# A change to a kernel

A Trainium2 kernel in raw Bass. Each change is traced through the code before it is run; then its result is given, and at the end why.

## The inputs

From the reference program:

~~~python
kernel_name = 'mk_cond_resid_d2_seqx_r8_72fc25'
_drawn_inputs = setup_inputs
def setup_inputs(seed: int=0):
    np.random.seed(seed)
    _w = jnp.asarray
    def _rec_inputs():
        import jax
        import jax.numpy as jnp
        _rk = jax.random.key(seed)
        x = -0.000125 + 0.9999 * jax.random.normal(jax.random.fold_in(_rk, 1), (64, 32, 512), jnp.float32)
        _lenS = 32 - jax.random.randint(jax.random.fold_in(_rk, 7), (64,), 0, max(1, 32 // 4) + 1, jnp.int32)
        _lenS2 = 32 - jax.random.randint(jax.random.fold_in(_rk, 8), (64,), 0, max(1, 32 // 4) + 1, jnp.int32)
        condB_codebook = -0.0625 + 0.715345 * jax.random.normal(jax.random.fold_in(_rk, 11), (64,), jnp.float32)
        itok_B_0_15 = jax.random.randint(jax.random.fold_in(_rk, 12), (64,), 0, 16, jnp.int32)
        return (x, condB_codebook, itok_B_0_15)
    x, condB_codebook, itok_B_0_15 = _rec_inputs()
    def _L0_cond_setup():
        import jax, jax.numpy as jnp
        import numpy as np
        GROUP = 128
        LORA_ALPHA = 32.0
        LORA_RANK = 64
        key = jax.random.key(seed)
        k1, k2, k3, k4 = jax.random.split(key, 4)
        O, I = (512, 512)
        x = jax.random.normal(k1, (4, 256, I), dtype=jnp.float32)
        weight = jax.random.normal(k2, (O, I), dtype=jnp.float32) * 0.02
        wg = weight.reshape(O, I // GROUP, GROUP)
        scale_log = jnp.log(jnp.clip(jnp.max(jnp.abs(wg), axis=2, keepdims=True), 1e-05))
        codebook = jnp.array([-1.0, -0.25, 0.0, 1.0], dtype=jnp.float32)
        lora_A = jax.random.normal(k3, (LORA_RANK, I), dtype=jnp.float32) * 0.02
        lora_B = jax.random.normal(k4, (O, LORA_RANK), dtype=jnp.float32) * 0.02
        return {'x': x, 'weight': weight, 'scale_log': scale_log, 'codebook': codebook, 'lora_A': lora_A, 'lora_B': lora_B}
    _L0_cond_all = _L0_cond_setup()
    _L0_cond_in = {k: v for k, v in _L0_cond_all.items() if k in ('weight', 'scale_log', 'lora_A', 'lora_B')}
    del _L0_cond_all
    def _L1_cond_setup():
        import jax, jax.numpy as jnp
        import numpy as np
        MAX_LORAS = 16
        IN, OUT = (512, 512)
        B, S = (8, 256)
        key = jax.random.key(seed)
        k1, k2, k3 = jax.random.split(key, 3)
        x = jax.random.normal(k1, (B, S, IN), dtype=jnp.float32)
        adapter_ids = jax.random.randint(k2, (B,), 0, MAX_LORAS)
        weight = jax.random.normal(k3, (MAX_LORAS, OUT, IN), dtype=jnp.float32) * 0.02
        return {'x': x, 'adapter_ids': adapter_ids, 'weight': weight}
    _L1_cond_all = _L1_cond_setup()
    _L1_cond_in = {k: v for k, v in _L1_cond_all.items() if k in ('weight',)}
    del _L1_cond_all
    return {'x': x, 'condB_codebook': condB_codebook, 'itok_B_0_15': itok_B_0_15, 'L0_cond_weight': _L0_cond_in['weight'], 'L0_cond_scale_log': _L0_cond_in['scale_log'], 'L0_cond_lora_A': _L0_cond_in['lora_A'], 'L0_cond_lora_B': _L0_cond_in['lora_B'], 'L1_cond_weight': _L1_cond_in['weight']}
def setup_inputs(seed=0):
    import zlib
    import numpy as np
    out = dict(_drawn_inputs(seed))
    spreads = {}
    factors = {}
    for name, (base, spread) in spreads.items():
        noise = np.random.default_rng([zlib.crc32(name.encode()), seed]).standard_normal(out[name].shape)
        drawn = base * np.exp(spread * noise) if base else spread * noise
        out[name] = jnp.asarray(drawn.astype(out[name].dtype))
    for name, factor in factors.items():
        out[name] = (out[name] * factor).astype(out[name].dtype)
    return out
~~~

## The kernel

This version passes the check below. Parts that the changes do not touch are left out, as marked.

~~~python
from contextlib import ExitStack
import concourse.bass as bass
from concourse import mybir
F32 = mybir.dt.float32
F32R = mybir.dt.float32r
I32 = mybir.dt.int32
U8 = mybir.dt.uint8
ALU = mybir.AluOpType
ACT = mybir.ActivationFunctionType
AX = mybir.AxisListType.X
P = 128
B = 64
S = 32
D = 512
K = D // P
NA = 16
RANK = 64
NC = 64
LEVELS = 6
TB = P // S
MAX_TILES = NA + (B - NA) // TB
CHUNKS = 4
CB = B // CHUNKS
BLK = K * S
ROW = K * D
RAW = 3
RING = 6
FIRST = 2
ON_DVE = (2, 3, 4)
ON_POOL = tuple(a for a in range(NA) if a not in ON_DVE)
YB = 4
TAIL_ON_POOL = (1, 2)
KEEP = 8
BIG = 3.0e38
def adapter_mlp(nc, x, codebook, ids, w0, scales, lora_a, lora_bt, w1, out):
    ctx = ExitStack()
    with ctx:
        def sb(name, shape, dt=F32):
            return ctx.enter_context(nc.sbuf_tensor(name, shape, dt))
        def sem(name):
            return ctx.enter_context(nc.semaphore(name))
# ... lines 42 to 47 left out
        scale_log = sb("scale_log", [P, K, K])
# ... lines 49 to 53 left out
        assert K == YB
        la, lb = y[0:RANK, 1, :], y[0:RANK, 2, :]
        masks = sb("masks", [P, 2, D], U8)
        w0_hi = sb("w0_hi", [P, 2, D], F32R)
        w0_lo = sb("w0_lo", [P, 2, D], F32R)
        tile_hi = sb("tile_hi", [P, 2, D], F32R)
        tile_lo = sb("tile_lo", [P, 2, D], F32R)
        ident = sb("ident", [P, P])
        cbk = sb("cbk", [P, NC])
        cb = sb("cb", [P, NC])
# ... lines 64 to 66 left out
        lower = sb("lower", [P, NC])
        key = sb("key", [P, NC])
        key2 = sb("key2", [P, NC])
        scratch = sb("scratch", [B, NA * B])
        hit = quant[:, K - 1, :].rearrange("p (r n) -> p r n", r=KEEP)
        steps = sb("steps", [P, NC])
        step_cb = sb("step_cb", [P, NC])
        more_mask = masks[:, 0, :]
        found = sb("found", [P, KEEP])
# ... lines 76 to 78 left out
        is_adapter = sb("is_adapter", [B, NA])
        n_steps = sb("n_steps", [P, 1])
        n_steps_i = sb("n_steps_i", [P, 1], I32)
        id_row_i = sb("id_row_i", [B, B], I32)
        id_col_i = sb("id_col_i", [B, 1], I32)
        id_row = sb("id_row", [B, B])
        id_col = sb("id_col", [B, 1])
        key_row = sb("key_row", [B, B])
        key_col = sb("key_col", [B, 1])
        smaller = sb("smaller", [B, 2, B])
        pos_less = sb("pos_less", [B, 2])
        rank = sb("rank", [B, 1])
        is_id = scratch[0:B, :].rearrange("p (a b) -> p a b", a=NA)
        count = sb("count", [B, NA])
        filled = scratch[0:B, 0:NA * NA].rearrange("p (a b) -> p a b", a=NA)
        tiles = sb("tiles", [B, NA])
        tile_end = sb("tile_end", [B, 2, NA])
        tile_beg = sb("tile_beg", [B, NA])
        beg_of = sb("beg_of", [B, NA])
        beg_b = sb("beg_b", [B, 1])
        slot = sb("slot", [B, 1])
        before = scratch[0:1, 0:MAX_TILES * NA].rearrange("p (t a) -> p t a", a=NA)
        adapter = sb("adapter", [1, MAX_TILES])
        adapter_part = scratch[0:1, 512:512 + 3 * MAX_TILES].rearrange("p (n t) -> p n t", n=3)
        assert MAX_TILES * NA <= 512
        tile_i = sb("tile_i", [1, MAX_TILES, 2], I32)
        end_i = sb("end_i", [1, NA], I32)
        pairs_f = sb("pairs_f", [1, 1])
        pairs_i = sb("pairs_i", [1, 1], I32)
        batch_i = sb("batch_i", [1, MAX_TILES * TB], I32)
        i_row = sb("i_row", [P, NC])
        i_col = sb("i_col", [P, 1])
        i_col_b = sb("i_col_b", [P, 1])
        i_slot = sb("i_slot", [B, MAX_TILES * TB])
        at_slot = i_slot
        i_tile = sb("i_tile", [1, MAX_TILES])
        i_tiles4 = sb("i_tiles4", [B, NA])
        ps0 = ctx.enter_context(nc.psum_tensor("ps0", [P, CHUNKS, D], F32))
        ps_y = ps0
        assert CHUNKS == YB
        ps_d = ctx.enter_context(nc.psum_tensor("ps_d", [P, 2, D], F32))
        ps_w = ctx.enter_context(nc.psum_tensor("ps_w", [P, D], F32))
        ps_v = ctx.enter_context(nc.psum_tensor("ps_v", [P, D], F32))
        val_ps = ps_v[:, 0:KEEP]
        batch_ps = ps_d[0:1, 0, 0:MAX_TILES * TB]
        ids_in, cb_in, lora_in = (sem(n) for n in ("ids_in", "cb_in", "lora_in"))
        w0_in = [sem(f"w0_in{i}") for i in range(2)]
        slog_in = sem("slog_in")
        x_in = [sem(f"x_in{c}") for c in range(CHUNKS)]
        raw_in = [sem(f"raw_in{r}") for r in range(RAW)]
        consts = sem("consts")
        pool_step = sem("pool_step")
        ident_ready = sem("ident_ready")
        dve_step = sem("dve_step")
        slots_ready = sem("slots_ready")
        slots_ps = sem("slots_ps")
        tables_ready = sem("tables_ready")
        batches_ready = sem("batches_ready")
# ... lines 137 to 154 left out
        split_pool = sem("split_pool")
        split_dve = sem("split_dve")
        tile_hi_ready = sem("tile_hi_ready")
        tile_ready = sem("tile_ready")
        tiles_done = sem("tiles_done")
# ... lines 160 to 163 left out
        def ring_slot(a):
            at = a % RING * 2 * ROW
            return pairs[:, at:at + ROW], pairs[:, at + ROW:at + 2 * ROW]
        def wait_for(eng, a, on_pool, on_dve):
            if a in ON_POOL:
                eng.wait_ge(on_pool, ON_POOL.index(a) + 1)
            else:
                eng.wait_ge(on_dve, ON_DVE.index(a) + 1)
        def add_eye(engine, a):
            r = raw[:, a % RAW, :]
            d = bass.AP(r.tensor, r.offset, [list(r.ap[0]), [D + P, K], [1, P]])
            eye = ident[:, :].rearrange("p (o n) -> p o n", o=1).broadcast_to([P, K, P])
            return engine.tensor_tensor(d, d, eye, ALU.add)
        def w_low(engine, a):
            hi, lo = ring_slot(a)
            return engine.tensor_tensor(lo, raw[:, a % RAW, :], hi.bitcast(F32), ALU.subtract)
        def load_values(eng, at, least, most):
            return nc.values_load_multi_w_load_instructions(at, engines=[eng.engine], min_val=least, max_val=most)[1]
        def load_batches(eng, i):
            found = load_values(eng, batch_i[0:1, bass.ds(i * (2 * TB), 2 * TB)], 0, B)
            return found[:TB], found[TB:]
        block = ctx.enter_context(nc.Block())
        @block.sync
        def _(sp):
            w0_blocks = w0.rearrange("(m p) n -> p m n", p=P)
            sp.dma_start(w0_sb[:, 0, :], w0_blocks[:, 0, :]).then_inc(w0_in[0], 16)
            sp.dma_start(scale_log[:, :, :], scales).then_inc(slog_in, 16)
            for c in range(CHUNKS):
                sp.dma_start(x1[:, c * ROW:(c + 1) * ROW].rearrange("p (q n) -> p q n", n=BLK),
                             x[c * CB:(c + 1) * CB].rearrange("q p n -> p q n")).then_inc(x_in[c], 16)
                if c == 0:
                    sp.dma_start(w0_sb[:, 1:, :], w0_blocks[:, 1:, :]).then_inc(w0_in[1], 16)
            sp.sem_inc(y_free, 2)
            for h in range(2):
                sp.sem_inc(stored[h], 1)
            sp.wait_ge(tables_ready, 1)
            sp.wait_ge(batches_ready, 1)
            pairs_n = sp.value_load(pairs_i[0:1, 0:1], min_val=B // TB // 2, max_val=MAX_TILES // 2)
            with sp.Fori(0, pairs_n) as i:
                to = load_batches(sp, i)
                for h in range(2):
                    t = 2 * i + h
                    sp.wait_ge(stored[h], i * (16 * TB) + 1)
                    sp.sem_inc(y_free, 1)
                    sp.wait_ge(y_ready, t + (YB + 1))
                    rows = y[:, bass.ds(t % YB, 1), :].rearrange("p o n -> p (o n)")
                    for j, b in enumerate(to[h]):
                        sp.dma_start(out[bass.ds(b % B, 1)].rearrange("b s n -> (b s) n"), rows[S * j:S * j + S, :],
                                     cond=b < B).then_inc(stored[h], 16)
            for h in range(2):
                sp.wait_ge(stored[h], pairs_n * (16 * TB) + 1)
            sp.sem_inc(all_stored, 1)
        @block.gpsimd
        def _(pool):
            g = nc.gpsimd
            made = [0]
            def link(ins):
                made[0] += 1
                ins.then_inc(pool_step, 1)
                pool.wait_ge(pool_step, made[0])
            def iota(t, pattern, cm=0, base=0):
                g.iota(t, pattern=pattern, base=base, channel_multiplier=cm,
                       allow_small_or_imprecise_dtypes=True).then_inc(consts, 1)
            pool.dma_start(id_row_i[:, :], ids.rearrange("(a n) -> a n", a=1).broadcast_to([B, B])).then_inc(ids_in, 16)
            pool.dma_start(id_col_i[:, :], ids.rearrange("(n a) -> n a", a=1)).then_inc(ids_in, 16)
            link(g.memset(ident[:, :], 0.0))
            g.affine_select(out=ident[:, :], in_=ident[:, :], compare_op=ALU.not_equal, fill=1.0, base=0,
                            pattern=[[-1, P]], channel_multiplier=1).then_inc(ident_ready, 1)
            g.memset(x1[:, B * BLK:], 0.0).then_inc(consts, 1)
            iota(i_row[:, :], [[1, NC]])
            iota(i_col[:, :], [[0, 1]], cm=1)
            iota(i_col_b[:, :], [[0, 1]], cm=1, base=-B)
            iota(i_slot[:, :], [[1, MAX_TILES * TB]])
            iota(i_tile[:, :], [[1, MAX_TILES]])
            iota(i_tiles4[:, :], [[TB, NA]])
            pool.wait_ge(consts, 7)
            pool.wait_ge(ident_ready, 1)
            def x_low(c):
                hi, lo = ring_slot(FIRST + c)
                pool.wait_ge(x_hi_ready, c + 1)
                g.tensor_tensor(lo, x1[:, c * ROW:(c + 1) * ROW], hi.bitcast(F32), ALU.subtract).then_inc(x_ready, 1)
            def tail(m):
                q, n = quant[:, m, :], norm[:, m, :]
                pool.wait_ge(quant_ready, TAIL_ON_POOL.index(m) + 1)
                link(g.tensor_tensor(q, q, n, ALU.subtract))
                link(g.tensor_tensor(q, q, n, ALU.add))
                for k in range(K):
                    cols = q[:, k * P:(k + 1) * P]
                    last = g.tensor_scalar(cols, cols, scale[:, m, k:k + 1], None, ALU.mult)
                link(last)
                g.tensor_tensor(q, q, delta[:, m, :], ALU.add).then_inc(weff_pool, 1)
            def compare(to, a, b, op):
                link(g.tensor_tensor(to, a, b, ALU.subtract))
                link(g.tensor_scalar(to, to, 0.0, None, op))
            def total(to, of, n):
                while n > 2:
                    n //= 2
                    link(g.tensor_tensor(of[:, :, 0:n], of[:, :, 0:n], of[:, :, n:2 * n], ALU.add))
                link(g.tensor_tensor(to.rearrange("p (r o) -> p r o", o=1), of[:, :, 0:1], of[:, :, 1:2], ALU.add))
            def tables():
                pool.wait_ge(ids_in, 32)
                g.tensor_copy(id_row[:, :], id_row_i[:, :])
                link(g.tensor_copy(id_col[:, :], id_col_i[:, :]))
                g.tensor_scalar(key_row[:, :], id_row[:, :], float(B), None, ALU.mult)
                link(g.tensor_scalar(key_col[:, :], id_col[:, :], float(B), None, ALU.mult))
                g.tensor_tensor(key_row[:, :], key_row[:, :], i_row[0:B, :], ALU.add)
                link(g.tensor_tensor(key_col[:, :], key_col[:, :], i_col[0:B, :], ALU.add))
                g.tensor_scalar(smaller[:, 0, :], key_row[:, :], key_col[:, 0:1], None, ALU.is_lt)
                g.tensor_scalar(smaller[:, 1, :], id_row[:, :], id_col[:, 0:1], None, ALU.is_lt)
                compare(is_id[:, :, :],
                        id_row[:, :].rearrange("p (o n) -> p o n", o=1).broadcast_to([B, NA, B]),
                        i_row[0:B, 0:NA].rearrange("p (n o) -> p n o", o=1).broadcast_to([B, NA, B]),
                        ALU.is_equal)
                total(pos_less[:, :], smaller[:, :, :], B)
                total(count[:, :], is_id[:, :, :], B)
                g.tensor_tensor(rank[:, :], pos_less[:, 0:1], pos_less[:, 1:2], ALU.subtract)
                compare(filled[:, :, :],
                        count[:, :].rearrange("p (n o) -> p n o", o=1).broadcast_to([B, NA, NA]),
                        i_tiles4[:, :].rearrange("p (o n) -> p o n", o=1).broadcast_to([B, NA, NA]),
                        ALU.is_gt)
                total(tiles[:, :], filled[:, :, :], NA)
                assert NA == 16
                src = tiles[:, :]
                for n, d in enumerate((1, 2, 4, 8)):
# ... lines 288 to 290 left out
                    src = dst
                ends = src
                g.tensor_scalar(end_i[:, 0:NA - 1], ends[0:1, 0:NA - 1], 1.0, None, ALU.add)
                g.tensor_scalar(is_adapter[:, :], i_row[0:B, 0:NA], id_col[:, 0:1], None, ALU.is_equal)
                link(g.tensor_tensor(tile_beg[:, :], ends, tiles[:, :], ALU.subtract))
                link(g.tensor_tensor(beg_of[:, :], is_adapter[:, :], tile_beg[:, :], ALU.mult))
                total(beg_b[:, :], beg_of[:, :].rearrange("p (o n) -> p o n", o=1), NA)
                link(g.tensor_scalar(beg_b[:, :], beg_b[:, :], float(TB), None, ALU.mult))
                link(g.tensor_tensor(slot[:, :], beg_b[:, :], rank[:, :], ALU.add))
                g.tensor_scalar(at_slot[:, :], i_slot[:, :], slot[:, 0:1], None, ALU.is_equal).then_inc(slots_ready, 1)
                compare(before, ends[0:1, :].rearrange("p (o n) -> p o n", o=1).broadcast_to([1, MAX_TILES, NA]),
                        i_tile[:, :].rearrange("p (t o) -> p t o", o=1).broadcast_to([1, MAX_TILES, NA]),
# ... lines 303 to 312 left out
                link(g.tensor_tensor(part[:, 2, :], part[:, 2, :], adapter[:, :], ALU.add))
                link(g.tensor_scalar(adapter[:, :], adapter[:, :], float(2 * RING), -float(RING), ALU.is_ge, ALU.mult))
                link(g.tensor_tensor(part[:, 2, :], part[:, 2, :], adapter[:, :], ALU.add))
                g.tensor_copy(tile_i[:, :, 0], part[:, 0, :])
                g.tensor_scalar(tile_i[:, :, 1], part[:, 2, :], float(2 * ROW), None, ALU.mult)
                ODD = 16
                link(g.tensor_scalar(odd[:, :], i_tile[:, 0:ODD], 2.0, 1.0, ALU.mult, ALU.add))
                compare(odd[:, :], odd[:, :], ends[0:1, NA - 1:NA].broadcast_to([1, ODD]), ALU.is_le)
# ... lines 321 to 323 left out
            def eye(a):
                pool.wait_ge(raw_in[a % RAW], 16 * (a // RAW + 1))
                add_eye(g, a).then_inc(eye_pool, 1)
            def split(a):
                pool.wait_ge(w_hi_ready, a + 1)
                w_low(g, a).then_inc(split_pool, 1)
            tables()
            for c in range(CHUNKS):
                x_low(c)
            pool.wait_ge(delta_ready, K)
            for m in TAIL_ON_POOL:
                tail(m)
            eye(0)
            eye(1)
            split(0)
            split(1)
            rest = [a for a in ON_POOL if a > 1]
            eye(rest[0])
# ... lines 342 to 346 left out
        def _(act):
            activation = nc.scalar.activation
            act.dma_start(cbk[:, :], codebook.rearrange("(a n) -> a n", a=1).broadcast_to([P, NC])).then_inc(cb_in, 16)
            act.dma_start(la, lora_a).then_inc(lora_in, 16)
            act.dma_start(lb, lora_bt).then_inc(lora_in, 16)
            def load_w(a):
                if a >= RAW:
                    wait_for(act, a - RAW, split_pool, split_dve)
                act.dma_start(raw[:, a % RAW, :], w1[a]).then_inc(raw_in[a % RAW], 16)
            def delta_out(m):
                act.wait_ge(delta_ps, m + 1)
                activation(delta[:, m, :], ps_d[:, m % 2, :], ACT.Copy, scale=0.5).then_inc(delta_ready, 1)
            def normalise(m):
                act.wait_ge(sum_ready, m + 1)
                for k in range(K):
                    cols = norm[:, m, k * P:(k + 1) * P]
                    last = activation(cols, cols, ACT.Copy, scale=inv_scale[:, m, k:k + 1])
                last.then_inc(norm_ready, 1)
            def x_high(c):
                act.wait_ge(x_in[c], 16)
                activation(ring_slot(FIRST + c)[0], x1[:, c * ROW:(c + 1) * ROW], ACT.Copy).then_inc(x_hi_ready, 1)
            def w0_high(m):
                act.wait_ge(turned_ready, m + 1)
                if m >= 2:
                    act.wait_ge(l0_done, CHUNKS * (m - 1))
                activation(w0_hi[:, m % 2, :], ps_w[:, :], ACT.Copy).then_inc(w0_hi_ready, 1)
            def x1_out(m, c):
                to = x1[:, bass.ds(c * ROW, ROW)].rearrange("p (q k s) -> p q k s", k=K, s=S)[:, :, m, :]
                activation(to, ps0[:, bass.ds(c, 1), :].rearrange("p c (q s) -> p (c q) s", s=S),
                           ACT.Copy).then_inc(x1_ready, 1)
            def x1_block(m):
                with act.Fori(0, CHUNKS) as c:
                    act.wait_ge(l0_done, c + (CHUNKS * m + 1))
                    x1_out(m, c)
            def w_high(a):
                wait_for(act, a, eye_pool, eye_dve)
                activation(ring_slot(a)[0], raw[:, a % RAW, :], ACT.Copy).then_inc(w_hi_ready, 1)
            def result(t1):
                act.wait_ge(tiles_done, t1 + 2)
                act.wait_ge(y_free, t1)
                at = bass.ds((t1 + (YB - 1)) % YB, 1)
                activation(y[:, at, :], ps_y[:, at, :], ACT.Copy).then_inc(y_ready, 1)
            act.wait_ge(slog_in, 16)
            activation(inv_scale[:, :, :], scale_log[:, :, :], ACT.Exp, scale=-1.0).then_inc(scale_ready, 1)
            activation(scale[:, :, :], scale_log[:, :, :], ACT.Exp).then_inc(scale_ready, 1)
            act.wait_ge(scale_ready, 2)
            delta_out(0)
            normalise(0)
            delta_out(1)
            normalise(1)
            delta_out(2)
# ... lines 398 to 406 left out
            w0_high(1)
            x1_block(1)
            w0_high(2)
            x1_block(2)
            w_high(0)
            w_high(1)
            w0_high(3)
            for c in range(CHUNKS):
                act.wait_ge(l0_done, CHUNKS * (K - 1) + c + 1)
                x1_out(K - 1, c)
                load_w(c + RAW)
                if c < CHUNKS - 1:
                    w_high(FIRST + c)
            act.wait_ge(tables_ready, 1)
            act.sem_inc(y_ready, YB)
            begin = 1
            w_high(RING - 1)
# ... lines 424 to 434 left out
        def _(dve):
            made = [0]
            def link(ins):
                made[0] += 1
                ins.then_inc(dve_step, 1)
                dve.wait_ge(dve_step, made[0])
# ... lines 441 to 471 left out
            def all_hits(at):
                settle(v.tensor_tensor(hit[:, :, :], key[:, :].rearrange("p (o n) -> p o n", o=1).broadcast_to([P, KEEP, NC]),
                                       at.rearrange("p (r o) -> p r o", o=1).broadcast_to([P, KEEP, NC]), ALU.is_equal))
                settle(v.tensor_tensor(hit[:, :, :], hit[:, :, :],
                                       cb[:, :].rearrange("p (o n) -> p o n", o=1).broadcast_to([P, KEEP, NC]), ALU.mult))
            def settle(ins):
                dve.drain()
# ... lines 479 to 489 left out
            def add_delta(m):
                dve.wait_ge(delta_ready, m + 1)
                if m <= 1:
                    dve.wait_ge(w0_in[m], 16)
                v.tensor_tensor(norm[:, m, :], delta[:, m, :], w0_sb[:, m, :], ALU.add).then_inc(sum_ready, 1)
            def first_step(m):
                dve.wait_ge(norm_ready, m + 1)
                v.tensor_copy(quant[:, m, :], cb[:, NC - 1:NC].broadcast_to([P, D]))
                link(v.tensor_scalar(masks[:, 0, :], norm[:, m, :], steps[:, 0:1], None, ALU.is_le))
            def kept_steps(m, begin, end):
                for r in range(begin, end):
                    last = v.copy_predicated(quant[:, m, :], masks[:, r % 2, :], val_ps[:, r:r + 1].broadcast_to([P, D]))
                    if r + 1 < KEEP:
                        last = v.tensor_scalar(masks[:, (r + 1) % 2, :], norm[:, m, :], steps[:, r + 1:r + 2], None,
                                               ALU.is_le)
                    link(last)
            def further_steps(m):
                with dve.If(steps_n > KEEP):
                    with dve.Fori(KEEP, NC) as r:
                        v.tensor_copy(one_step[:, 0:1], steps[:, bass.ds(r, 1)])
                        settle(v.tensor_copy(one_step[:, 1:2], step_cb[:, bass.ds(r, 1)]))
                        settle(v.tensor_scalar(more_mask, norm[:, m, :], one_step[:, 0:1], None, ALU.is_le))
                        settle(v.copy_predicated(quant[:, m, :], more_mask, one_step[:, 1:2].broadcast_to([P, D])))
            def tail(m):
                q, n = quant[:, m, :], norm[:, m, :]
                if m in TAIL_ON_POOL:
                    v.nop().then_inc(quant_ready, 1)
                    return
                link(v.tensor_tensor(q, q, n, ALU.subtract))
                link(v.tensor_tensor(q, q, n, ALU.add))
                for k in range(K):
                    cols = q[:, k * P:(k + 1) * P]
                    last = v.scalar_tensor_tensor(cols, cols, scale[:, m, k:k + 1], delta[:, m, k * P:(k + 1) * P],
                                                  ALU.mult, ALU.add)
                last.then_inc(weff_dve, 1)
            def w0_low(m):
                dve.wait_ge(w0_hi_ready, m + 1)
                if m >= 2:
                    dve.wait_ge(l0_done, CHUNKS * (m - 1))
                v.tensor_tensor(w0_lo[:, m % 2, :], ps_w[:, :], w0_hi[:, m % 2, :].bitcast(F32),
                                ALU.subtract).then_inc(w0_ready, 1)
# ... lines 531 to 548 left out
            def eye(a):
                dve.wait_ge(raw_in[a % RAW], 16 * (a // RAW + 1))
                add_eye(v, a).then_inc(eye_dve, 1)
            eye(ON_DVE[0])
            w0_low(K - 1)
            dve.wait_ge(slots_ps, 1)
            v.tensor_scalar(batch_i[:, :], batch_ps, float(B), None, ALU.add).then_inc(batches_ready, 1)
            for a in ON_DVE:
                if a + 1 in ON_DVE:
                    eye(a + 1)
                dve.wait_ge(w_hi_ready, a + 1)
                w_low(v, a).then_inc(split_dve, 1)
            def place(parts, h, j):
                return parts[:, h, :].rearrange("p (k q s) -> p k q s", k=K, s=S)[:, :, j, :]
            def batch_of(b):
                return x1[:, bass.ds(b * BLK, BLK)].rearrange("p (k s) -> p k s", s=S)
            dve.wait_ge(batches_ready, 1)
            dve.wait_ge(tables_ready, 1)
            pairs_n = dve.value_load(pairs_i[0:1, 0:1], min_val=B // TB // 2, max_val=MAX_TILES // 2)
            dve.wait_ge(x1_ready, CHUNKS * K)
            with dve.Fori(0, pairs_n) as i:
                batches = load_batches(dve, i)
                for h in range(2):
                    t = 2 * i + h
                    dve.wait_ge(tiles_done, t + 1)
                    for j, b in enumerate(batches[h]):
                        v.tensor_copy(place(tile_hi, h, j), batch_of(b)).then_inc(tile_hi_ready, 1)
                    dve.wait_ge(tile_hi_ready, TB * t + TB)
                    for j, b in enumerate(batches[h]):
                        hi = place(tile_hi, h, j)
                        v.tensor_tensor(place(tile_lo, h, j), batch_of(b), hi.bitcast(F32),
                                        ALU.subtract).then_inc(tile_ready, 1)
        @block.tensor
        def _(pe):
            mm = nc.tensor.matmul
            pe.nop().then_inc(tiles_done, 2)
            def lora(m):
                if m >= 2:
                    pe.wait_ge(delta_ready, m - 1)
                mm(ps_d[:, m % 2, :], lb[:, m * P:(m + 1) * P], la, start=True, stop=True).then_inc(delta_ps, 1)
            def turn(m):
                if m in TAIL_ON_POOL:
                    pe.wait_ge(weff_pool, TAIL_ON_POOL.index(m) + 1)
                else:
                    pe.wait_ge(weff_dve, 1 if m == 0 else K - len(TAIL_ON_POOL))
                if m >= 1:
                    pe.wait_ge(w0_ready, m)
                for k in range(K):
                    to = ps_w[:, k * P:(k + 1) * P]
# ... lines 598 to 601 left out
            def layer0(m):
                pe.wait_ge(w0_ready, m + 1)
                parts = ((w0_hi, 0), (w0_lo, 0), (w0_hi, ROW))
                with pe.Fori(0, CHUNKS) as c:
                    if m == 0:
                        pe.wait_ge(x_ready, c + 1)
                    else:
                        pe.wait_ge(x1_ready, c + (CHUNKS * (m - 1) + 1))
                    for n, (w, low) in enumerate(parts):
                        for k in range(K):
                            cols = pairs[:, bass.ds(c * (2 * ROW) + (FIRST * 2 * ROW + low), ROW)].rearrange("p (q k s) -> p q k s", k=K, s=S)
                            last = mm(ps0[:, bass.ds(c, 1), :].rearrange("p c n -> p (c n)"),
                                      w[:, m % 2, k * P:(k + 1) * P], cols[:, :, k, :],
                                      start=(n == 0 and k == 0), stop=(n == 2 and k == K - 1))
                    last.then_inc(l0_done, 1)
            pe.wait_ge(lora_in, 32)
            for m in range(K):
                lora(m)
            pe.wait_ge(ident_ready, 1)
            for m in range(K):
                turn(m)
                layer0(m)
                if m == K - 2:
                    pe.wait_ge(slots_ready, 1)
                    pe.wait_ge(delta_ready, K)
                    mm(batch_ps, i_col_b[0:B, :], at_slot[:, :], start=True, stop=True).then_inc(slots_ps, 1)
            pe.wait_ge(tables_ready, 1)
            pairs_n = pe.value_load(pairs_i[0:1, 0:1], min_val=B // TB // 2, max_val=MAX_TILES // 2)
            with pe.Fori(0, pairs_n) as i:
                parts_of = load_values(pe, tile_i[0:1, bass.ds(2 * i, 2), :].rearrange("p t n -> p (t n)"), 0,
                                       (RING - 1) * 2 * ROW)
                for h in range(2):
                    t = 2 * i + h
                    need, at = parts_of[2 * h:2 * h + 2]
                    pe.wait_ge(tile_ready, TB * t + TB)
                    pe.wait_ge(split_pool, need + 1)
                    pe.wait_ge(y_ready, t + 1)
                    bank = ps_y[:, bass.ds(t % YB, 1), :].rearrange("p o n -> p (o n)")
                    parts = ((tile_hi, 0), (tile_lo, 0), (tile_hi, ROW))
                    for n, (xs, low) in enumerate(parts):
                        for k in range(K):
                            last = mm(bank, xs[:, h, k * P:(k + 1) * P],
                                      pairs[:, bass.ds(at + (low + k * D), D)],
                                      start=(n == 0 and k == 0), stop=(n == 2 and k == K - 1))
                    last.then_inc(tiles_done, 1)
def kernel(x, condB_codebook, itok_B_0_15, L0_cond_weight, L0_cond_scale_log, L0_cond_lora_A, L0_cond_lora_B,
           L1_cond_weight):
    import numpy as np
    import concourse.bacc as bacc
    from concourse.bass_utils import run_bass_kernel_spmd as run
    arrays = {
        "x_t": x.reshape(B, S, K, P).transpose(0, 3, 2, 1).reshape(B, P, BLK),
        "codebook": condB_codebook,
        "ids": itok_B_0_15,
        "w0": L0_cond_weight,
        "scales": L0_cond_scale_log.reshape(K, P, K).transpose(1, 0, 2),
        "lora_a": L0_cond_lora_A,
        "lora_bt": L0_cond_lora_B.T,
        "w1_t": L1_cond_weight.reshape(NA, D, K, P).transpose(0, 3, 2, 1).reshape(NA, P, ROW),
    }
    arrays = {name: np.ascontiguousarray(a) for name, a in arrays.items()}
    nc = bacc.Bacc("TRN2", target_bir_lowering=False, num_devices=1)
    args = [nc.dram_tensor(name, a.shape, mybir.dt.from_np(a.dtype), kind="ExternalInput").ap()
            for name, a in arrays.items()]
    out = nc.dram_tensor("result", (B, S, D), F32, kind="ExternalOutput").ap()
    adapter_mlp(nc, *args, out)
    return run(nc, [arrays], core_ids=[0]).results[0]["result"]
~~~

## The check

Each version is built for the chip and then run in the instruction-level simulator with its race detector on. The run must end, and the outputs must be finite and agree with the reference within bounds. A version can fail by a data race, a semaphore race, a deadlock, NaN or inf, wrong values, a read of memory that it has not written, or a refusal by the build. The simulator fills memory that was never written with NaN and refuses most reads of bytes that still belong to an earlier tile. The race detector takes semaphore waits and drains, with what follows from them, as order. Queue order serves between TensorE's matmuls and transposes, except in the row-tile case below; on another engine it does not order a compute instruction's write after an earlier compute instruction's read, whatever the distance. It also counts as data races, when nothing orders them, two engines on one PSUM bank and 32-partition quadrant, reads included; two matmuls from different row tiles of one tiling mode into one bank and quadrant; and two Pool instructions in which different Q7 cores both read or both write the same 16 partitions, the cores being counted from each operand's start partition. A wait on an engine's compute instruction covers its earlier compute instructions. Most reads of SBUF or PSUM bytes last written under another tensor's name are refused, padding included.

## Change 1, to the kernel above

~~~diff
--- before.py
+++ after.py
@@ -28,8 +28,10 @@
 FIRST = 2
 ON_DVE = (2, 3, 4)
 ON_POOL = tuple(a for a in range(NA) if a not in ON_DVE)
+TILE_BUFS = 4
 YB = 4
 TAIL_ON_POOL = (1, 2)
+ROUND = float(2 ** 23)
 KEEP = 8
 BIG = 3.0e38
 def adapter_mlp(nc, x, codebook, ids, w0, scales, lora_a, lora_bt, w1, out):
@@ -54,10 +56,9 @@
         assert K == YB
         la, lb = y[0:RANK, 1, :], y[0:RANK, 2, :]
         masks = sb("masks", [P, 2, D], U8)
-        w0_hi = sb("w0_hi", [P, 2, D], F32R)
-        w0_lo = sb("w0_lo", [P, 2, D], F32R)
-        tile_hi = sb("tile_hi", [P, 2, D], F32R)
-        tile_lo = sb("tile_lo", [P, 2, D], F32R)
+        tile_hi = sb("tile_hi", [P, TILE_BUFS, D], F32R)
+        tile_lo = sb("tile_lo", [P, TILE_BUFS, D], F32R)
+        w0_hi, w0_lo = tile_hi[:, 2:4, :], tile_lo[:, 2:4, :]
         ident = sb("ident", [P, P])
         cbk = sb("cbk", [P, NC])
         cb = sb("cb", [P, NC])
@@ -67,7 +68,7 @@
         lower = sb("lower", [P, NC])
         key = sb("key", [P, NC])
         key2 = sb("key2", [P, NC])
-        scratch = sb("scratch", [B, NA * B])
+        scratch = sb("scratch", [1, MAX_TILES * NA + 3 * MAX_TILES])
         hit = quant[:, K - 1, :].rearrange("p (r n) -> p r n", r=KEEP)
         steps = sb("steps", [P, NC])
         step_cb = sb("step_cb", [P, NC])
@@ -79,40 +80,31 @@
         is_adapter = sb("is_adapter", [B, NA])
         n_steps = sb("n_steps", [P, 1])
         n_steps_i = sb("n_steps_i", [P, 1], I32)
-        id_row_i = sb("id_row_i", [B, B], I32)
         id_col_i = sb("id_col_i", [B, 1], I32)
-        id_row = sb("id_row", [B, B])
         id_col = sb("id_col", [B, 1])
-        key_row = sb("key_row", [B, B])
-        key_col = sb("key_col", [B, 1])
-        smaller = sb("smaller", [B, 2, B])
-        pos_less = sb("pos_less", [B, 2])
-        rank = sb("rank", [B, 1])
-        is_id = scratch[0:B, :].rearrange("p (a b) -> p a b", a=NA)
-        count = sb("count", [B, NA])
-        filled = scratch[0:B, 0:NA * NA].rearrange("p (a b) -> p a b", a=NA)
+        ones = sb("ones", [B, B])
+        earlier = sb("earlier", [B, B])
+        counts = sb("counts", [B, 2, NA])
         tiles = sb("tiles", [B, NA])
         tile_end = sb("tile_end", [B, 2, NA])
         tile_beg = sb("tile_beg", [B, NA])
         beg_of = sb("beg_of", [B, NA])
-        beg_b = sb("beg_b", [B, 1])
         slot = sb("slot", [B, 1])
         before = scratch[0:1, 0:MAX_TILES * NA].rearrange("p (t a) -> p t a", a=NA)
         adapter = sb("adapter", [1, MAX_TILES])
-        adapter_part = scratch[0:1, 512:512 + 3 * MAX_TILES].rearrange("p (n t) -> p n t", n=3)
-        assert MAX_TILES * NA <= 512
-        tile_i = sb("tile_i", [1, MAX_TILES, 2], I32)
+        adapter_part = scratch[0:1, MAX_TILES * NA:].rearrange("p (n t) -> p n t", n=3)
+        tile_i = sb("tile_i", [1, MAX_TILES + 2], I32)
         end_i = sb("end_i", [1, NA], I32)
         pairs_f = sb("pairs_f", [1, 1])
         pairs_i = sb("pairs_i", [1, 1], I32)
-        batch_i = sb("batch_i", [1, MAX_TILES * TB], I32)
+        batch_f = sb("batch_f", [1, MAX_TILES * TB // 2])
+        batch_i = sb("batch_i", [1, MAX_TILES * TB // 2], I32)
         i_row = sb("i_row", [P, NC])
         i_col = sb("i_col", [P, 1])
         i_col_b = sb("i_col_b", [P, 1])
         i_slot = sb("i_slot", [B, MAX_TILES * TB])
         at_slot = i_slot
         i_tile = sb("i_tile", [1, MAX_TILES])
-        i_tiles4 = sb("i_tiles4", [B, NA])
         ps0 = ctx.enter_context(nc.psum_tensor("ps0", [P, CHUNKS, D], F32))
         ps_y = ps0
         assert CHUNKS == YB
@@ -120,6 +112,7 @@
         ps_w = ctx.enter_context(nc.psum_tensor("ps_w", [P, D], F32))
         ps_v = ctx.enter_context(nc.psum_tensor("ps_v", [P, D], F32))
         val_ps = ps_v[:, 0:KEEP]
+        counts_ps = ps_w[0:B, 0:2 * NA].rearrange("p (n a) -> p n a", n=2)
         batch_ps = ps_d[0:1, 0, 0:MAX_TILES * TB]
         ids_in, cb_in, lora_in = (sem(n) for n in ("ids_in", "cb_in", "lora_in"))
         w0_in = [sem(f"w0_in{i}") for i in range(2)]
@@ -130,6 +123,9 @@
         pool_step = sem("pool_step")
         ident_ready = sem("ident_ready")
         dve_step = sem("dve_step")
+        members_ready = sem("members_ready")
+        counts_ps_ready = sem("counts_ps_ready")
+        counts_ready = sem("counts_ready")
         slots_ready = sem("slots_ready")
         slots_ps = sem("slots_ps")
         tables_ready = sem("tables_ready")
@@ -180,14 +176,16 @@
         def load_values(eng, at, least, most):
             return nc.values_load_multi_w_load_instructions(at, engines=[eng.engine], min_val=least, max_val=most)[1]
         def load_batches(eng, i):
-            found = load_values(eng, batch_i[0:1, bass.ds(i * (2 * TB), 2 * TB)], 0, B)
+            twos = load_values(eng, batch_i[0:1, bass.ds(i * TB, TB)], 0, (B + 2) * B)
+            found = [b for two in twos for b in (two // (B + 1), two % (B + 1))]
             return found[:TB], found[TB:]
         block = ctx.enter_context(nc.Block())
         @block.sync
         def _(sp):
             w0_blocks = w0.rearrange("(m p) n -> p m n", p=P)
+            sp.dma_start(la, lora_a).then_inc(lora_in, 16)
+            sp.dma_start(lb, lora_bt).then_inc(lora_in, 16)
             sp.dma_start(w0_sb[:, 0, :], w0_blocks[:, 0, :]).then_inc(w0_in[0], 16)
-            sp.dma_start(scale_log[:, :, :], scales).then_inc(slog_in, 16)
             for c in range(CHUNKS):
                 sp.dma_start(x1[:, c * ROW:(c + 1) * ROW].rearrange("p (q n) -> p q n", n=BLK),
                              x[c * CB:(c + 1) * CB].rearrange("q p n -> p q n")).then_inc(x_in[c], 16)
@@ -224,7 +222,6 @@
             def iota(t, pattern, cm=0, base=0):
                 g.iota(t, pattern=pattern, base=base, channel_multiplier=cm,
                        allow_small_or_imprecise_dtypes=True).then_inc(consts, 1)
-            pool.dma_start(id_row_i[:, :], ids.rearrange("(a n) -> a n", a=1).broadcast_to([B, B])).then_inc(ids_in, 16)
             pool.dma_start(id_col_i[:, :], ids.rearrange("(n a) -> n a", a=1)).then_inc(ids_in, 16)
             link(g.memset(ident[:, :], 0.0))
             g.affine_select(out=ident[:, :], in_=ident[:, :], compare_op=ALU.not_equal, fill=1.0, base=0,
@@ -235,9 +232,10 @@
             iota(i_col_b[:, :], [[0, 1]], cm=1, base=-B)
             iota(i_slot[:, :], [[1, MAX_TILES * TB]])
             iota(i_tile[:, :], [[1, MAX_TILES]])
-            iota(i_tiles4[:, :], [[TB, NA]])
+            g.memset(ones[:, :], 1.0).then_inc(consts, 1)
             pool.wait_ge(consts, 7)
-            pool.wait_ge(ident_ready, 1)
+            g.affine_select(out=earlier[:, :], in_=ones[:, :], compare_op=ALU.is_gt, fill=0.0, base=0,
+                            pattern=[[1, B]], channel_multiplier=-1).then_inc(consts, 1)
             def x_low(c):
                 hi, lo = ring_slot(FIRST + c)
                 pool.wait_ge(x_hi_ready, c + 1)
@@ -261,27 +259,17 @@
                     link(g.tensor_tensor(of[:, :, 0:n], of[:, :, 0:n], of[:, :, n:2 * n], ALU.add))
                 link(g.tensor_tensor(to.rearrange("p (r o) -> p r o", o=1), of[:, :, 0:1], of[:, :, 1:2], ALU.add))
             def tables():
-                pool.wait_ge(ids_in, 32)
-                g.tensor_copy(id_row[:, :], id_row_i[:, :])
+                pool.wait_ge(ids_in, 16)
                 link(g.tensor_copy(id_col[:, :], id_col_i[:, :]))
-                g.tensor_scalar(key_row[:, :], id_row[:, :], float(B), None, ALU.mult)
-                link(g.tensor_scalar(key_col[:, :], id_col[:, :], float(B), None, ALU.mult))
-                g.tensor_tensor(key_row[:, :], key_row[:, :], i_row[0:B, :], ALU.add)
-                link(g.tensor_tensor(key_col[:, :], key_col[:, :], i_col[0:B, :], ALU.add))
-                g.tensor_scalar(smaller[:, 0, :], key_row[:, :], key_col[:, 0:1], None, ALU.is_lt)
-                g.tensor_scalar(smaller[:, 1, :], id_row[:, :], id_col[:, 0:1], None, ALU.is_lt)
-                compare(is_id[:, :, :],
-                        id_row[:, :].rearrange("p (o n) -> p o n", o=1).broadcast_to([B, NA, B]),
-                        i_row[0:B, 0:NA].rearrange("p (n o) -> p n o", o=1).broadcast_to([B, NA, B]),
-                        ALU.is_equal)
-                total(pos_less[:, :], smaller[:, :, :], B)
-                total(count[:, :], is_id[:, :, :], B)
-                g.tensor_tensor(rank[:, :], pos_less[:, 0:1], pos_less[:, 1:2], ALU.subtract)
-                compare(filled[:, :, :],
-                        count[:, :].rearrange("p (n o) -> p n o", o=1).broadcast_to([B, NA, NA]),
-                        i_tiles4[:, :].rearrange("p (o n) -> p o n", o=1).broadcast_to([B, NA, NA]),
-                        ALU.is_gt)
-                total(tiles[:, :], filled[:, :, :], NA)
+                pool.wait_ge(consts, 8)
+                g.tensor_scalar(is_adapter[:, :], i_row[0:B, 0:NA], id_col[:, 0:1], None,
+                                ALU.is_equal).then_inc(members_ready, 1)
+                pool.wait_ge(members_ready, 1)
+                pool.wait_ge(counts_ready, 1)
+                assert TB == 4
+                link(g.tensor_scalar(tiles[:, :], counts[:, 0, :], 1.0 / TB, 0.375, ALU.mult, ALU.add))
+                link(g.tensor_scalar(tiles[:, :], tiles[:, :], ROUND, None, ALU.add))
+                link(g.tensor_scalar(tiles[:, :], tiles[:, :], -ROUND, None, ALU.add))
                 assert NA == 16
                 src = tiles[:, :]
                 for n, d in enumerate((1, 2, 4, 8)):
@@ -291,12 +279,11 @@
                     src = dst
                 ends = src
                 g.tensor_scalar(end_i[:, 0:NA - 1], ends[0:1, 0:NA - 1], 1.0, None, ALU.add)
-                g.tensor_scalar(is_adapter[:, :], i_row[0:B, 0:NA], id_col[:, 0:1], None, ALU.is_equal)
                 link(g.tensor_tensor(tile_beg[:, :], ends, tiles[:, :], ALU.subtract))
+                link(g.tensor_scalar(tile_beg[:, :], tile_beg[:, :], float(TB), None, ALU.mult))
+                link(g.tensor_tensor(tile_beg[:, :], tile_beg[:, :], counts[:, 1, :], ALU.add))
                 link(g.tensor_tensor(beg_of[:, :], is_adapter[:, :], tile_beg[:, :], ALU.mult))
-                total(beg_b[:, :], beg_of[:, :].rearrange("p (o n) -> p o n", o=1), NA)
-                link(g.tensor_scalar(beg_b[:, :], beg_b[:, :], float(TB), None, ALU.mult))
-                link(g.tensor_tensor(slot[:, :], beg_b[:, :], rank[:, :], ALU.add))
+                total(slot[:, :], beg_of[:, :].rearrange("p (o n) -> p o n", o=1), NA)
                 g.tensor_scalar(at_slot[:, :], i_slot[:, :], slot[:, 0:1], None, ALU.is_equal).then_inc(slots_ready, 1)
                 compare(before, ends[0:1, :].rearrange("p (o n) -> p o n", o=1).broadcast_to([1, MAX_TILES, NA]),
                         i_tile[:, :].rearrange("p (t o) -> p t o", o=1).broadcast_to([1, MAX_TILES, NA]),
@@ -313,8 +300,9 @@
                 link(g.tensor_tensor(part[:, 2, :], part[:, 2, :], adapter[:, :], ALU.add))
                 link(g.tensor_scalar(adapter[:, :], adapter[:, :], float(2 * RING), -float(RING), ALU.is_ge, ALU.mult))
                 link(g.tensor_tensor(part[:, 2, :], part[:, 2, :], adapter[:, :], ALU.add))
-                g.tensor_copy(tile_i[:, :, 0], part[:, 0, :])
-                g.tensor_scalar(tile_i[:, :, 1], part[:, 2, :], float(2 * ROW), None, ALU.mult)
+                link(g.tensor_scalar(part[:, 0, :], part[:, 0, :], float(RING), None, ALU.mult))
+                link(g.tensor_tensor(part[:, 0, :], part[:, 0, :], part[:, 2, :], ALU.add))
+                g.tensor_copy(tile_i[:, 0:MAX_TILES], part[:, 0, :])
                 ODD = 16
                 link(g.tensor_scalar(odd[:, :], i_tile[:, 0:ODD], 2.0, 1.0, ALU.mult, ALU.add))
                 compare(odd[:, :], odd[:, :], ends[0:1, NA - 1:NA].broadcast_to([1, ODD]), ALU.is_le)
@@ -331,10 +319,11 @@
             for c in range(CHUNKS):
                 x_low(c)
             pool.wait_ge(delta_ready, K)
-            for m in TAIL_ON_POOL:
-                tail(m)
+            tail(1)
+            pool.wait_ge(ident_ready, 1)
             eye(0)
             eye(1)
+            tail(2)
             split(0)
             split(1)
             rest = [a for a in ON_POOL if a > 1]
@@ -347,8 +336,7 @@
         def _(act):
             activation = nc.scalar.activation
             act.dma_start(cbk[:, :], codebook.rearrange("(a n) -> a n", a=1).broadcast_to([P, NC])).then_inc(cb_in, 16)
-            act.dma_start(la, lora_a).then_inc(lora_in, 16)
-            act.dma_start(lb, lora_bt).then_inc(lora_in, 16)
+            act.dma_start(scale_log[:, :, :], scales).then_inc(slog_in, 16)
             def load_w(a):
                 if a >= RAW:
                     wait_for(act, a - RAW, split_pool, split_dve)
@@ -382,7 +370,7 @@
                 wait_for(act, a, eye_pool, eye_dve)
                 activation(ring_slot(a)[0], raw[:, a % RAW, :], ACT.Copy).then_inc(w_hi_ready, 1)
             def result(t1):
-                act.wait_ge(tiles_done, t1 + 2)
+                act.wait_ge(tiles_done, t1 + TILE_BUFS)
                 act.wait_ge(y_free, t1)
                 at = bass.ds((t1 + (YB - 1)) % YB, 1)
                 activation(y[:, at, :], ps_y[:, at, :], ACT.Copy).then_inc(y_ready, 1)
@@ -391,6 +379,8 @@
             activation(scale[:, :, :], scale_log[:, :, :], ACT.Exp).then_inc(scale_ready, 1)
             act.wait_ge(scale_ready, 2)
             delta_out(0)
+            act.wait_ge(counts_ps_ready, 1)
+            activation(counts[:, :, :], counts_ps, ACT.Copy).then_inc(counts_ready, 1)
             normalise(0)
             delta_out(1)
             normalise(1)
@@ -407,16 +397,20 @@
             w0_high(1)
             x1_block(1)
             w0_high(2)
-            x1_block(2)
             w_high(0)
             w_high(1)
+            x1_block(2)
             w0_high(3)
+            load_w(3)
+            load_w(4)
             for c in range(CHUNKS):
                 act.wait_ge(l0_done, CHUNKS * (K - 1) + c + 1)
                 x1_out(K - 1, c)
-                load_w(c + RAW)
+                if c == 2:
+                    load_w(5)
                 if c < CHUNKS - 1:
                     w_high(FIRST + c)
+            load_w(RING)
             act.wait_ge(tables_ready, 1)
             act.sem_inc(y_ready, YB)
             begin = 1
@@ -552,14 +546,16 @@
             eye(ON_DVE[0])
             w0_low(K - 1)
             dve.wait_ge(slots_ps, 1)
-            v.tensor_scalar(batch_i[:, :], batch_ps, float(B), None, ALU.add).then_inc(batches_ready, 1)
+            twos = batch_ps.rearrange("p (n s) -> p n s", s=2)
+            link(v.tensor_scalar(batch_f[:, :], twos[:, :, 0], float(B + 1), float((B + 2) * B), ALU.mult, ALU.add))
+            v.tensor_tensor(batch_i[:, :], batch_f[:, :], twos[:, :, 1], ALU.add).then_inc(batches_ready, 1)
             for a in ON_DVE:
                 if a + 1 in ON_DVE:
                     eye(a + 1)
                 dve.wait_ge(w_hi_ready, a + 1)
                 w_low(v, a).then_inc(split_dve, 1)
-            def place(parts, h, j):
-                return parts[:, h, :].rearrange("p (k q s) -> p k q s", k=K, s=S)[:, :, j, :]
+            def place(parts, at, j):
+                return parts[:, at, :].rearrange("p o (k q s) -> p (o k) q s", k=K, s=S)[:, :, j, :]
             def batch_of(b):
                 return x1[:, bass.ds(b * BLK, BLK)].rearrange("p (k s) -> p k s", s=S)
             dve.wait_ge(batches_ready, 1)
@@ -571,17 +567,18 @@
                 for h in range(2):
                     t = 2 * i + h
                     dve.wait_ge(tiles_done, t + 1)
+                    at = bass.ds(t % TILE_BUFS, 1)
                     for j, b in enumerate(batches[h]):
-                        v.tensor_copy(place(tile_hi, h, j), batch_of(b)).then_inc(tile_hi_ready, 1)
+                        v.tensor_copy(place(tile_hi, at, j), batch_of(b)).then_inc(tile_hi_ready, 1)
                     dve.wait_ge(tile_hi_ready, TB * t + TB)
                     for j, b in enumerate(batches[h]):
-                        hi = place(tile_hi, h, j)
-                        v.tensor_tensor(place(tile_lo, h, j), batch_of(b), hi.bitcast(F32),
+                        hi = place(tile_hi, at, j)
+                        v.tensor_tensor(place(tile_lo, at, j), batch_of(b), hi.bitcast(F32),
                                         ALU.subtract).then_inc(tile_ready, 1)
         @block.tensor
         def _(pe):
             mm = nc.tensor.matmul
-            pe.nop().then_inc(tiles_done, 2)
+            pe.nop().then_inc(tiles_done, TILE_BUFS)
             def lora(m):
                 if m >= 2:
                     pe.wait_ge(delta_ready, m - 1)
@@ -615,7 +612,11 @@
                                       start=(n == 0 and k == 0), stop=(n == 2 and k == K - 1))
                     last.then_inc(l0_done, 1)
             pe.wait_ge(lora_in, 32)
-            for m in range(K):
+            lora(0)
+            pe.wait_ge(members_ready, 1)
+            mm(counts_ps[:, 0, :], ones[:, :], is_adapter[:, :], start=True, stop=True)
+            mm(counts_ps[:, 1, :], earlier[:, :], is_adapter[:, :], start=True, stop=True).then_inc(counts_ps_ready, 1)
+            for m in range(1, K):
                 lora(m)
             pe.wait_ge(ident_ready, 1)
             for m in range(K):
@@ -627,23 +628,27 @@
                     mm(batch_ps, i_col_b[0:B, :], at_slot[:, :], start=True, stop=True).then_inc(slots_ps, 1)
             pe.wait_ge(tables_ready, 1)
             pairs_n = pe.value_load(pairs_i[0:1, 0:1], min_val=B // TB // 2, max_val=MAX_TILES // 2)
-            with pe.Fori(0, pairs_n) as i:
-                parts_of = load_values(pe, tile_i[0:1, bass.ds(2 * i, 2), :].rearrange("p t n -> p (t n)"), 0,
-                                       (RING - 1) * 2 * ROW)
-                for h in range(2):
-                    t = 2 * i + h
-                    need, at = parts_of[2 * h:2 * h + 2]
+            def some_tiles(i, n):
+                of_tiles = load_values(pe, tile_i[0:1, bass.ds(TILE_BUFS * i, n)], 0, RING * NA - 1)
+                for h in range(n):
+                    t = TILE_BUFS * i + h
                     pe.wait_ge(tile_ready, TB * t + TB)
-                    pe.wait_ge(split_pool, need + 1)
+                    pe.wait_ge(split_pool, of_tiles[h] // RING + 1)
                     pe.wait_ge(y_ready, t + 1)
-                    bank = ps_y[:, bass.ds(t % YB, 1), :].rearrange("p o n -> p (o n)")
+                    at = of_tiles[h] % RING * (2 * ROW)
                     parts = ((tile_hi, 0), (tile_lo, 0), (tile_hi, ROW))
                     for n, (xs, low) in enumerate(parts):
                         for k in range(K):
-                            last = mm(bank, xs[:, h, k * P:(k + 1) * P],
+                            last = mm(ps_y[:, h, :], xs[:, h, k * P:(k + 1) * P],
                                       pairs[:, bass.ds(at + (low + k * D), D)],
                                       start=(n == 0 and k == 0), stop=(n == 2 and k == K - 1))
                     last.then_inc(tiles_done, 1)
+            assert TILE_BUFS == YB == 4
+            quads_n = pairs_n // 2
+            with pe.Fori(0, quads_n) as i:
+                some_tiles(i, TILE_BUFS)
+            with pe.If(pairs_n > quads_n * 2):
+                some_tiles(quads_n, 2)
 def kernel(x, condB_codebook, itok_B_0_15, L0_cond_weight, L0_cond_scale_log, L0_cond_lora_A, L0_cond_lora_B,
            L1_cond_weight):
     import numpy as np
~~~

### Trace

1. The diff, hunk by hunk.
- Constants `TILE_BUFS = 4` and `ROUND = 2**23`.
- `tile_hi`/`tile_lo` grow to 4 slots; `w0_hi`/`w0_lo` become views of slots 2 and 3.
- `scratch` shrinks to [1, 532]. Row and key tables go; `ones`, `earlier`, `counts`, `batch_f` come. `tile_i` becomes [1, 30], `batch_i` [1, 56]. `i_tiles4` goes.
- `counts_ps` in `ps_w`; three new semaphores.
- `load_batches` unpacks two batches per value. The `la`/`lb` DMAs move to SP, `scales` to ACT; one ids DMA goes.
- Pool: `ones`, `earlier`, the moved `ident_ready` wait, new table arithmetic, packed `tile_i`, eyes before `tail(2)`.
- ACT: `result` waits `t1 + TILE_BUFS`, copies `counts`, and has a new order of `w_high`, `x1_block` and `load_w`.
- DVE: packed `batch_i`, slots `t % 4`. PE: nop adds 4, two count matmuls, a loop over quads plus an `If`.

2. Does a tile overwrite layer 0 weights still in use? DVE's t=2 writes slot 2 and waits only `tiles_done >= 3`, already met by the nop's 4. Before the loop, though, stands `dve.wait_ge(x1_ready, CHUNKS * K)`, 16. The last four `x1_out` each follow `l0_done` 13 to 16, and those come from the last matmuls of layer 0. PE's reads are therefore over, and PE itself waited `w0_ready`, which covers DVE's own reads of `w0_hi` and writes of `w0_lo`. Both views carry the name of `tile_hi`/`tile_lo`, so no foreign-name read arises. Ordered.

3. Slot reuse in the tile loop.
- DVE t=0..3 pass at 4 and fill slots 0..3. At t=4 it waits for 5, which is tile 0's last matmul; PE had waited `tile_ready >= 4` for that tile, so DVE's own slot-0 accesses are done too. At t=27 it waits for 28 = 4 + 24 tiles, so tile 23 (slot 3) is done.
- ACT: tile 0 is t1=1 and waits for 5 = 4 + 1. Tile 27 is t1=28 and waits for 32 = 4 + 28. Correct.
- PE: t = 4i + h, slot h and bank `ps_y[:, h, :]`, equal to t % 4. At t=4 `y_ready >= 5` is the initial 4 plus ACT's copy of tile 0.

4. Quads and the remainder. `MAX_TILES` is 16 + 12 = 28, `pairs_n` 8 to 14. With 14, `quads_n` is 7, the last load is columns 24..27, and `14 > 14` is false. With 13, `quads_n` is 6 and the `If` runs tiles 24 and 25, matching DVE's 26 tiles. The bound for `ds(4 * quads_n, 2)` reaches 28..29, inside 30 columns, which explains the padding; it is never executed there. The inner `n` rebinding leaves `range(n)` already formed.

5. Packing of `tile_i`. The value is need*6 + slot, at most 95 by declaration. `// RING` gives need, `% RING * (2 * ROW)` gives 0..20480. The furthest column is 20480 + 2048 + 1536 + 512 = 24576, the end of six ring slots. The two arithmetic steps are linked, and the unlinked copy is followed by linked Pool instructions. How `tables` raises `tables_ready` and clamps the need is left out.

6. Packing of `batch_i`. The PSUM value is p = b - 64, or 0 for an empty slot. 65*p0 + 66*64 + p1 equals 65*b0 + b1. The maximum is 65*64 + 64 = 4224 = (B+2)*B, so `// 65` and `% 65` return 0..64. The loop's load at pair 13 takes columns 52..55 of 56. The first DVE instruction is linked; the second has just one PSUM tensor input, which the Trainium skill's PSUM page requires. `ps_d` bank 0 has no other user by then, PE having waited `delta_ready` K. Register division by 65 and 6 is new (earlier moduli are powers of two); the Trainium skill does not say whether it lowers.

7. Counting matmuls. `ones` is the seventh `consts` increment: x1 memset 1, five iotas, `ones`. `earlier` waits for 7 and makes 8. Its condition m - k > 0 keeps 1 where k < m, so `counts[m, 1, a]` is the number of earlier batches with adapter a. `members_ready` comes from the later Pool instruction and follows the wait for 8, so PE sees both matrices. The second start=True clears bits of the bank, not data, as the PSUM page of the Trainium skill states, and the first group is already complete.

8. Could `turn(0)` write `ps_w` while ACT still reads `counts_ps`? `normalise(0)` follows the counts copy on ACT, and its `norm_ready` covers it. DVE's `first_step(0)` waits for that, `tail(0)` raises `weff_dve`, and PE's turn waits for it. Neither a bank conflict nor an overwrite.

9. Values of the tables. c/4 + 0.375 gives 0.375, 0.625, 0.875, 1.125, 1.375, 1.625 for c = 0..5; adding and removing 2^23 in fp32 rounds to 0,1,1,1,1,2, the ceiling of c/4. All three steps are linked. Then 4*(ends - tiles) + rank, masked by `is_adapter` and summed, is the slot. `is_adapter` is complete by `pool.wait_ge(members_ready, 1)`. `scratch` 448 + 84 = 532 fits exactly.

10. Start-up cycle? Pool waits `counts_ready` from ACT, which needs `delta_ps` 1 and `counts_ps_ready`; PE gives those after `lora_in` 32 and `members_ready`, which Pool raised before waiting. ACT's `slog_in` is fed by its own earlier DMA. No cycle. `la`/`lb` lie in `y`, which is also `quant`; DVE's `first_step(1)` writes there only after `add_delta(3)` has waited for `delta_ready` 4, which follows `delta_ps` 4, so the lora reads are over.

11. Pool reorder. `eye(0)` and `eye(1)` now precede `tail(2)`. They need `raw_in` from loads 0 and 1, whose lines are left out between `delta_out(2)` and `w0_high(1)` or near; nothing up to `w0_high(1)` needs `tail(2)`, since turn(1) needs only `tail(1)`. Then `w0_high(2)` needs turn(2), hence `tail(2)`, which follows the eyes. Pool's `ident` read is behind the moved wait. DVE's eye(2) relies on a PE turn having waited `ident_ready`, through the left-out `w0_low` calls.

12. ACT reorder.
- `w_high(0)` and `w_high(1)` write ring slots 0 and 1, while layer 0 reads 2..5.
- `load_w(3)` and `load_w(4)` wait for Pool's splits 0 and 1, which need `w_hi_ready` 1 and 2, already issued.
- c=0: `w_high(2)` needs DVE eye(2). c=1: `w_high(3)` needs eye(3), fed by load 3.
- c=2: `load_w(5)` needs `split_dve` 1, which follows `w_high(2)`; `w_high(4)` needs eye(4), fed by load 4.
- `load_w(6)` needs `split_dve` 2, after `w_high(3)`.
Every wait is for something issued earlier; the ring writes follow `l0_done` 13, 14, 15 of the chunk they replace.

13. `place` now has [P, 1, D]; merging o=1 with k gives strides 128 and 32 as before. Step 2's aliasing is the riskiest new access, closed by `dve.wait_ge(x1_ready, CHUNKS * K)`. No race, cycle or wrong index was found; what remains open is the register division and the left-out lines. The forecast is a pass.

Verdict before the run: it passes the check (chance of passing: 84 in 100).

### Result

The version passed the check.

## Why change 1 passed

A near version failed with a data race:

~~~text
PsumBankConflict: PSUM bank conflict (core 0): DVE WRITE(ps_v) and the earlier PE WRITE(ps_v) both use PSUM bank 7, partitions 0-31, and nothing orders them: the earlier instruction is PE instruction #3 and engine DVE is only synchronized with PE instructions through #0.
Prior Instruction I-1916 :  PE Matmult out=[dt.float32@ps_v_set+80:[[512, 64], [1, 16]]] in=[dt.float32@is_adapter_set:[[16, 64], [1, 16]], dt.float32@earlier_set:[[64, 64], [1, 64]]] start_tensor_calc=True stop_tensor_calc=True tile_size=(64, 64) tile_position=(0, 0)  update:S[counts_ps_ready]++1
[cut]
~~~

From that version to this one:

~~~diff
--- before.py
+++ after.py
@@ -113,5 +113,5 @@
         ps_v = ctx.enter_context(nc.psum_tensor("ps_v", [P, D], F32))
         val_ps = ps_v[:, 0:KEEP]
-        counts_ps = ps_v[0:B, NC:NC + 2 * NA].rearrange("p (n a) -> p n a", n=2)
+        counts_ps = ps_w[0:B, 0:2 * NA].rearrange("p (n a) -> p n a", n=2)
         batch_ps = ps_d[0:1, 0, 0:MAX_TILES * TB]
         ids_in, cb_in, lora_in = (sem(n) for n in ("ids_in", "cb_in", "lora_in"))
~~~

The easiest place to break was the new use of PSUM for the counts. `counts_ps = ps_w[0:B, 0:2 * NA]` borrows a bank whose next PE user is `turn(0)`. The chain is: PE raises `counts_ps_ready`; ACT waits for it, copies `counts`, then runs `normalise(0)`, which raises `norm_ready`; DVE's `first_step(0)` waits for that and its `tail(0)` raises `weff_dve`; PE waits for `weff_dve` before it writes `ps_w` again. DVE reads `ps_w` in `w0_low` only after `w0_hi_ready`.

The near version put the counts in `ps_v[0:B, NC:NC + 2 * NA]`. The message shows the second count matmul at offset 80, which is `NC` + `NA`, against a DVE write of `ps_v`, both in bank 7, partitions 0-31. DVE was synchronized with PE only through #0, and the matmul is #3. The DVE write is likely the one that fills `val_ps`, columns 0 to 7; its lines are left out. The columns need not overlap: the check and the Trainium skill's PSUM page both decide by bank and 32-partition quadrant. By that page such an overlap raises an error on trn2 (not run).

The trace in hindsight. The forecast was right, and step 8 decided it: it orders ACT's read of `counts_ps` before PE's next write of `ps_w`. Step 11 is false in "turn(1) needs only `tail(1)`": turn(1) also waits for `w0_ready` >= 1 through `if m >= 1`; its conclusion about `tail(2)` stands. Step 11 also rests on left-out load lines and left-out `w0_low` calls, and step 5 on the left-out part of `tables`. The result settles step 6's doubt for the build and simulator: the register `// (B + 1)` and `// RING` are accepted and give right values. A run on a chip is not run. Recounting 24576, 4224, 95, 532 and the `tiles_done` values gives the same numbers.

To carry over. When a change adds small matmul outputs to a PSUM bank that already has users, list every engine that touches that bank and quadrant, at any column, and find the wait that orders each against the new write and its reader.
